# A change to a kernel

A Trainium2 kernel in Tile for eight cores. Each change is traced through the code before it is run; then its result is given, and at the end why.

## The inputs

From the reference program:

~~~python
kernel_name = 'mk_vit_tower_d1_tok_img4096_r4_a9e5e8'
~~~

The reference program's inputs, by name, type and shape, before any split over the cores:

~~~text
x: bfloat16 [32, 64, 64, 2]
L0_tok_A_abslog: bfloat16 [64, 64]
L0_tok_A_phase: bfloat16 [64, 64]
L0_attn_Wq: bfloat16 [1024, 4096]
L0_attn_Wk: bfloat16 [1024, 1024]
L0_attn_Wv: bfloat16 [1024, 1024]
L0_attn_Wo: bfloat16 [4096, 1024]
L0_ffn_gate_w: bfloat16 [8, 1024]
L0_ffn_base_w: bfloat16 [1024, 1024]
L0_ffn_base_b: bfloat16 [1024]
L0_ffn_lora_A: bfloat16 [8, 16, 1024]
L0_ffn_lora_B: bfloat16 [8, 1024, 16]
~~~

## The kernel

This version passes the check below.

~~~python
import math
import ml_dtypes
import numpy as np
from concourse import mybir
from concourse.kernels.custom_comms.mesh import (
    tile_mesh_allgather_device,
    tile_mesh_alltoall_device,
)
BF = mybir.dt.bfloat16
F32 = mybir.dt.float32
ALU = mybir.AluOpType
ACT = mybir.ActivationFunctionType
AX = mybir.AxisListType
GROUP = [list(range(8))]
CORES = ("core_a", "core_b", "hbm")
TWO_PI = 2.0 * math.pi
ROUND = 1.5 * 2.0**23
GCLAMP = 80.0
def input_shard_spec():
    return {
        "x": (None, CORES, None, None),
        "L0_tok_A_abslog": (CORES, None),
        "L0_tok_A_phase": (CORES, None),
    }
def _tables():
    p = np.arange(128)
    t = p % 64
    c = {}
    c["ident"] = np.eye(128)
    same = (p[:, None] // 64) == (p[None, :] // 64)
    tri = (t[:, None] <= t[None, :]).astype(np.float64) - (t[:, None] <= 31)
    c["tri"] = np.where(same, tri, 0.0)
    half = np.arange(64)
    inv = 1.0 / 10000.0 ** (2.0 * half / 128)
    fr = t[:, None] * inv[None, :]
    cos, sin = np.cos(fr), np.sin(fr)
    c["cosk"] = np.concatenate([cos, cos], 1)
    c["sink"] = np.concatenate([-sin, sin], 1)
    s = 1.0 / math.sqrt(128.0)
    c["cosq"] = c["cosk"] * s
    c["sinq"] = c["sink"] * s
    col = np.arange(64)
    valid = col[None, :] <= t[:, None]
    c["madd"] = np.tile(np.where(valid, 0.0, -1e30), (1, 4))
    c["m01"] = np.where(valid, 1.0, 0.0)
    c["ones"] = np.full((128, 128), 1.0 / 1024)
    names = ["ident", "tri", "cosk", "sink", "cosq", "sinq", "madd", "m01", "ones"]
    pos, at = {}, 0
    for n in names:
        pos[n] = (at, at + c[n].shape[1])
        at += c[n].shape[1]
    bf = np.concatenate([c[n] for n in names], 1).astype(ml_dtypes.bfloat16)
    mult = np.concatenate([np.arange(128), 128 * np.arange(8), 128 * np.arange(8)])
    off = np.zeros((128, 144))
    lo, hi = slice(0, 64), slice(64, 128)
    off[lo, 0:128], off[hi, 0:128] = 0.25, 0.0
    off[lo, 128:136], off[hi, 128:136] = 0.25, 0.5
    off[lo, 136:144], off[hi, 136:144] = 0.5, 0.75
    f = off.astype(np.float32)
    bd = np.zeros((8, 8, 144))
    for h in range(8):
        bd[h, h] = mult
    return bf, pos, f, bd.reshape(8, 1152).astype(ml_dtypes.bfloat16)
def kernel(tc, ins, outs):
    nc = tc.nc
    out = outs[0]
    bf_np, pos, f_np, bd_np = _tables()
    cb_d = nc.inline_tensor(bf_np, name="cb_table")
    bd_d = nc.inline_tensor(bd_np, name="bd_table")
    cf_d = nc.inline_tensor(f_np, name="cf_table")
    x_d, al_d, ph_d = ins["x"], ins["L0_tok_A_abslog"], ins["L0_tok_A_phase"]
    wq_d, wk_d, wv_d, wo_d = (ins["L0_attn_W" + n] for n in "qkvo")
    gw_d, bw_d, bb_d = ins["L0_ffn_gate_w"], ins["L0_ffn_base_w"], ins["L0_ffn_base_b"]
    la_d, lb_d = ins["L0_ffn_lora_A"], ins["L0_ffn_lora_B"]
    V, S, G, T = nc.vector, nc.scalar, nc.gpsimd, nc.tensor
    def after(inst, *earlier):
        for e in earlier:
            tc.add_manual_dep(
                inst.ins,
                e.ins.name,
                mybir.DependencyInfo(mybir.DependencyClass.NoSync, mybir.DependencyReason.DATA),
                reason="engine order",
            )
        return inst
    with tc.sbuf_pool(name="main", bufs=1) as mp, tc.psum_pool(name="ps", bufs=1) as pp:
        def bank(tag, bufs=1, dt=F32):
            return pp.tile([128, 512 if dt == F32 else 1024], dt, tag=tag, bufs=bufs, name=tag)
        mm_ps = lambda name="mm": bank("mm", 2)
        tr_ps = lambda name="tr": bank("tr", 1, BF)
        sa_ps = lambda name="sa": bank("sa")
        pt_ps = lambda name="pt": bank("pt", 1, BF)
        ot_ps = lambda name="ot": bank("ot")
        ac_ps = lambda name="ac": bank("ac", 2)
        NLE = "natural_log_exp_and_others"
        S.preload_act_table_set(NLE)
        ring = tc.sbuf_pool(name="ring", bufs=5)
        wp = ring.__enter__()
        tokp = tc.sbuf_pool(name="tokp", bufs=1)
        kp = tokp.__enter__()
        NID = 128
        cb = mp.tile([128, bf_np.shape[1]], BF, name="cb")
        al = kp.tile([8, 2, 2, 64], BF, name="al")
        bd = kp.tile([8, 1152], BF, name="bd")
        xs = kp.tile([128, 2, 128], BF, name="xs")
        cf = kp.tile([128, 144], F32, name="cf")
        for w, src in enumerate((al_d, ph_d)):
            nc.sync.dma_start(
                out=al[:, w], in_=src[:, :].unsqueeze(1).broadcast_to([8, 2, 64])
            )
        nc.scalar.dma_start(out=bd[:], in_=bd_d[:, :])
        idt = mp.tile([128, 128], BF, name="idt")
        nc.scalar.dma_start(out=idt[:], in_=cb_d[:, 0:NID])
        nc.sync.dma_start(
            out=xs[:], in_=x_d[:, :, :, :].rearrange("(a c) h n r -> (c h) a (n r)", a=2)
        )
        nc.sync.dma_start(out=cf[:], in_=cf_d[:, :])
        cst = {n: cb[:, a:b] for n, (a, b) in pos.items()}
        ident = idt[:]
        if True:
            def wchunk(src, gate=None, pool=None, tag="w"):
                w = (pool or wp).tile([128, 4096], BF, tag=tag, name=tag)
                v = w[:].rearrange("p (a n) -> p a n", a=src.shape[1])
                if gate is not None:
                    G.tensor_copy(w[0:1, 0:1], gate)
                nc.sync.dma_start(out=v, in_=src)
                return v
            rows = lambda d, n: d[n * 512 : (n + 1) * 512, :].rearrange("(k p) n -> p k n", p=128)
            cols = lambda d, n: d[:, n * 512 : (n + 1) * 512].rearrange("(k p) n -> p k n", p=128)
            bw = [wchunk(rows(bw_d, n)) for n in range(2)]
            nc.sync.dma_start(out=cb[:], in_=cb_d[:, :])
            la = kp.tile([128, 1024], BF, name="la")
            nc.sync.dma_start(out=la[:], in_=la_d[:, :, :].rearrange("e r d -> (e r) d"))
            gw = kp.tile([8, 1024], BF, name="gw")
            nc.sync.dma_start(out=gw[:], in_=gw_d[:, :])
            lb = kp.tile([128, 8, 8, 16], BF, name="lb")
            nc.sync.dma_start(out=lb[:], in_=lb_d[:, :, :].rearrange("e (p k) r -> p e k r", k=8))
            wk = [wchunk(cols(wk_d, 0))]
            lbk = kp.tile([128, 8, 8, 16], BF, name="lbk")
            G.tensor_copy(lbk[:].rearrange("p k e r -> p e k r"), lb[:])
            aps = ot_ps("aps")
            for w in range(2):
                T.matmul(
                    aps[:, 8 * w : 8 * w + 8],
                    lhsT=al[:, w].rearrange("h d n -> h (d n)"),
                    rhs=ident[0:8, 0:8],
                    start=True,
                    stop=True,
                )
            HB = ((0, 3), (3, 6), (6, 8))
            def outer(w, h0, h1, ps):
                T.matmul(
                    ps[:, 0 : (h1 - h0) * 144],
                    lhsT=al[:, w].rearrange("h d n -> h (d n)"),
                    rhs=bd[:, h0 * 144 : h1 * 144],
                    start=True,
                    stop=True,
                )
                return ps[:, 0 : (h1 - h0) * 144].rearrange("p (h k) -> p h k", k=144)
            mag_ps = [outer(0, *HB[i], p) for i, p in enumerate((ac_ps(), ac_ps(), sa_ps()))]
            ang_ps = [outer(1, *HB[i], p) for i, p in enumerate((mm_ps(), mm_ps(), pp.tile([128, 512], F32, tag="tr", name="trf")))]
            ang = kp.tile([128, 8, 144], F32, name="ang")
            rnd = kp.tile([128, 8, 144], F32, name="rnd")
            mag = kp.tile([128, 8, 144], F32, name="mag")
            tab = kp.tile([128, 8, 144], BF, name="tab")
            sm = kp.tile([128, 12, 2, 8], F32, name="sm")
            apt = kp.tile([128, 2, 8], F32, name="apt")
            s3 = lambda k: sm[:, k]
            V.tensor_copy(apt[:], aps[:, 0:16].rearrange("p (w h) -> p w h", w=2))
            V.tensor_scalar(s3(0)[:, 0], apt[:, 1], 1.0 / TWO_PI, 0.25, op0=ALU.mult, op1=ALU.add)
            V.tensor_scalar(s3(0)[:, 1], apt[:, 1], 1.0 / TWO_PI, None, op0=ALU.mult)
            V.tensor_scalar(s3(1), s3(0), ROUND, ROUND, op0=ALU.add, op1=ALU.subtract)
            V.tensor_tensor(s3(0), s3(0), s3(1), op=ALU.subtract)
            eA = kp.tile([128, 8], F32, name="eA")
            exps = [S.activation(eA[:], apt[:, 0], ACT.Exp)]
            for i, (h0, h1) in enumerate(HB):
                exps.append(S.activation(mag[:, h0:h1], mag_ps[i], ACT.Exp))
            sins = [after(S.activation(s3(2), s3(0), ACT.Sin, scale=TWO_PI), *exps)]
            for i, (h0, h1) in enumerate(HB):
                V.scalar_tensor_tensor(
                    ang[:, h0:h1],
                    ang_ps[i],
                    1.0 / TWO_PI,
                    cf[:].unsqueeze(1).broadcast_to([128, h1 - h0, 144]),
                    op0=ALU.mult,
                    op1=ALU.add,
                )
                V.tensor_scalar(rnd[:, h0:h1], ang[:, h0:h1], ROUND, ROUND, op0=ALU.add, op1=ALU.subtract)
                V.tensor_tensor(ang[:, h0:h1], ang[:, h0:h1], rnd[:, h0:h1], op=ALU.subtract)
                sins.append(after(S.activation(rnd[:, h0:h1], ang[:, h0:h1], ACT.Sin, scale=TWO_PI), *exps))
                G.tensor_tensor(tab[:, h0:h1], mag[:, h0:h1], rnd[:, h0:h1], op=ALU.mult)
            nle = after(S.preload_act_table_set(NLE), *sins)
            V.tensor_scalar(s3(3)[:, 1], s3(0)[:, 1], TWO_PI, None, op0=ALU.mult)
            V.tensor_copy(s3(3)[:, 0], apt[:, 0])
            V.tensor_tensor(s3(4), s3(3), s3(3), op=ALU.mult)
            V.tensor_tensor(s3(5)[:, 0], s3(4)[:, 0], s3(4)[:, 1], op=ALU.add)
            V.reciprocal(s3(5)[:, 1], s3(5)[:, 0])
            V.scalar_tensor_tensor(
                s3(6), s3(3), 2.0, s3(5)[:, 1].unsqueeze(1).broadcast_to([128, 2, 8]), op0=ALU.mult, op1=ALU.mult
            )
            b2 = lambda ap: ap.unsqueeze(1).broadcast_to([128, 2, 8])
            V.tensor_tensor(s3(7), s3(2), b2(eA[:]), op=ALU.mult)
            V.tensor_scalar(s3(7)[:, 0], s3(7)[:, 0], -1.0, None, op0=ALU.add)
            V.tensor_tensor(s3(8), s3(7), b2(s3(6)[:, 0]), op=ALU.mult)
            V.tensor_tensor(s3(9), s3(7), b2(s3(6)[:, 1]), op=ALU.mult)
            V.tensor_tensor(s3(10)[:, 0], s3(8)[:, 0], s3(9)[:, 1], op=ALU.add)
            V.tensor_tensor(s3(10)[:, 1], s3(8)[:, 1], s3(9)[:, 0], op=ALU.subtract)
            xd = kp.tile([128, 2, 2, 2, 64], BF, name="xd")
            for r in range(2):
                src = xs[:].rearrange("p a (n r) -> p a r n", r=2)[:, :, r, :]
                G.tensor_copy(xd[:, r], src.unsqueeze(2).broadcast_to([128, 2, 2, 64]))
            cr = bank("pt")
            for r in range(2):
                for a in range(2):
                    k = (2 * r + a) * 128
                    T.matmul(
                        cr[:, k : k + 128],
                        lhsT=xd[:, r, a].rearrange("p d n -> p (d n)"),
                        rhs=ident,
                        start=True,
                        stop=True,
                    )
            crs = kp.tile([128, 2, 8, 32], BF, name="crs")
            for r in range(2):
                S.copy(crs[:, r], cr[:, 256 * r : 256 * r + 256].rearrange("p (c h) -> p h c", h=8))
            pq = kp.tile([128, 3, 8, 2, 8], F32, name="pq")
            pab = kp.tile([128, 2, 8, 8], BF, name="pab")
            w1 = kp.tile([128, 8, 8, 32], BF, name="w1")
            w2 = kp.tile([128, 8, 8, 32], BF, name="w2")
            send = kp.tile([128, 8, 256], BF, name="send")
            sv = send[:].rearrange("p s (h j c) -> p h j s c", h=8, j=8)
            for i, (h0, h1) in enumerate(HB):
                n = h1 - h0
                t2 = tab[:, h0:h1, 128:144].rearrange("p h (w j) -> p h w j", w=2)
                dd = lambda k: s3(10)[:, k, h0:h1].unsqueeze(2).broadcast_to([128, n, 16]).rearrange("p h (w j) -> p h w j", w=2)
                V.tensor_tensor(pq[:, 0, h0:h1], t2, dd(0), op=ALU.mult)
                V.tensor_tensor(pq[:, 1, h0:h1], t2, dd(1), op=ALU.mult)
                V.tensor_tensor(pab[:, 0, h0:h1], pq[:, 0, h0:h1, 0], pq[:, 1, h0:h1, 1], op=ALU.add)
                V.tensor_tensor(pab[:, 1, h0:h1], pq[:, 0, h0:h1, 1], pq[:, 1, h0:h1, 0], op=ALU.subtract)
                for k, dst in ((0, w1), (1, w2)):
                    eng = G if i == 2 and k == 1 else V
                    eng.tensor_tensor(
                        dst[:, h0:h1],
                        crs[:, k, h0:h1].unsqueeze(2).broadcast_to([128, n, 8, 32]),
                        pab[:, k, h0:h1].unsqueeze(3).broadcast_to([128, n, 8, 32]),
                        op=ALU.mult,
                    )
            for q in range(4):
                hp = mm_ps("hp")
                for k in range(2):
                    h = 2 * q + k
                    o = hp[:, 256 * k : 256 * k + 256]
                    for i, w in enumerate((w1, w2)):
                        T.matmul(o, lhsT=tab[:, h, 0:128], rhs=w[:, h].rearrange("p j c -> p (j c)"), start=i == 0, stop=i == 1)
                    i4 = o.rearrange("p (j s c) -> p j s c", j=8, s=8)
                    (V.tensor_copy if k == 0 else S.copy)(sv[:, h], i4)
            rec = mp.tile([128, 8, 256], BF, name="rec")
            tile_mesh_alltoall_device(tc, rec[:], send[:], replica_groups=GROUP)
            rv = rec[:].rearrange("p r (h j c) -> p (r h) j c", h=8, j=8)
            rj = rec[:].rearrange("p r (h j c) -> p j (r h) c", h=8, j=8)
            stat = sa_ps("stat")
            mu, e2 = stat[:, 0:256], stat[:, 256:512]
            v3 = lambda ap: ap.rearrange("p (h c) -> p h c", c=4)
            sq = kp.tile([128, 8, 256], BF, name="sq")
            hT = mp.tile([128, 8, 4, 64], BF, name="hT")
            xT = mp.tile([128, 8, 4, 64], BF, name="xT")
            epst = mp.tile([128, 1], F32, name="epst")
            V.memset(epst[:], 1e-5)
            sqv = sq[:].rearrange("p r (h j c) -> p j (r h) c", h=8, j=8)
            S.square(sq[:, 0:3], rec[:, 0:3])
            V.tensor_tensor(sq[:, 3:8], rec[:, 3:8], rec[:, 3:8], op=ALU.mult)
            for j in range(8):
                T.matmul(v3(mu), lhsT=cst["ones"], rhs=rj[:, j], start=j == 0, stop=j == 7)
            for j in range(8):
                T.matmul(v3(e2), lhsT=cst["ones"], rhs=sqv[:, j], start=j == 0, stop=j == 7)
            mus = kp.tile([128, 2, 256], F32, name="mus")
            rstd = kp.tile([128, 256], F32, name="rstd")
            S.copy(mus[:, 0], mu)
            hc = kp.tile([128, 8, 4, 64], BF, name="hc")
            V.tensor_tensor(mus[:, 1], mus[:, 0], mus[:, 0], op=ALU.mult)
            V.tensor_tensor(mus[:, 1], e2, mus[:, 1], op=ALU.subtract)
            V.tensor_scalar(mus[:, 1], mus[:, 1], 0.0, None, op0=ALU.max)
            after(S.activation(rstd[:], mus[:, 1], ACT.Ln, bias=epst[:]), nle)
            rsb = kp.tile([128, 4, 64], BF, name="rsb")
            S.activation(rsb[:].rearrange("p c h -> p h c"), v3(rstd[:]), ACT.Exp, scale=-0.5)
            for tt in range(2):
                cs = slice(2 * tt, 2 * tt + 2)
                for j in range(0, 8, 4):
                    V.tensor_tensor(
                        hc[:, j : j + 4, cs, :].rearrange("p j c h -> p j h c"),
                        rj[:, j : j + 4, :, cs],
                        v3(mus[:, 0])[:, :, cs].unsqueeze(1).broadcast_to([128, 4, 64, 2]),
                        op=ALU.subtract,
                    )
                for j in range(0, 8, 4):
                    V.tensor_tensor(
                        xT[:, j : j + 4, cs, :],
                        hc[:, j : j + 4, cs, :],
                        rsb[:, cs, :].unsqueeze(1).broadcast_to([128, 4, 2, 64]),
                        op=ALU.mult,
                    )
            wt_ps = lambda: pp.tile([128, 1024], BF, tag="ac", bufs=2, name="wt")
            baseT = mp.tile([128, 8, 1024], BF, name="baseT")
            for i in range(2):
                for j in range(0, 8, 2):
                    t = wt_ps()
                    for k in range(2):
                        for o in range(4):
                            T.transpose(
                                t[:, (4 * k + o) * 128 : (4 * k + o) * 128 + 128],
                                bw[i][:, o, (j + k) * 128 : (j + k) * 128 + 128],
                                ident,
                            )
                    S.copy(baseT[:, j : j + 2, 512 * i : 512 * i + 512], t[:].rearrange("p (j o) -> p j o", j=2))
            laT = mp.tile([128, 8, 136], BF, name="laT")
            t = wt_ps()
            for j in range(8):
                T.transpose(t[:, j * 128 : j * 128 + 128], la[:, j * 128 : j * 128 + 128], ident)
            S.copy(laT[:, :, 0:128], t[:].rearrange("p (j e) -> p j e", j=8))
            t = wt_ps()
            for j in range(8):
                T.transpose(t[:, j * 8 : j * 8 + 8], gw[:, j * 128 : j * 128 + 128], ident[0:8, 0:8])
            S.copy(laT[:, :, 128:136], t[:, 0:64].rearrange("p (j e) -> p j e", j=8))
            lbT = mp.tile([128, 1024], BF, name="lbT")
            t = wt_ps()
            for j in range(8):
                T.transpose(t[:, j * 128 : j * 128 + 128], lbk[:, j].rearrange("p e r -> p (e r)"), ident)
            S.copy(lbT[:].rearrange("p (d k) -> p k d", k=8), t[:].rearrange("p (k d) -> p k d", k=8))
            xl = lambda j, tt: xT[:, j, 2 * tt : 2 * tt + 2, :].rearrange("p c h -> p (c h)")
            gate = rec[0:1, 0, 0:1]
            wk.append(wchunk(cols(wk_d, 1), gate))
            bias = mp.tile([128, 1024], BF, name="bias")
            wv = [wchunk(cols(wv_d, n), gate) for n in range(2)]
            nc.sync.dma_start(out=bias[:], in_=bb_d[:].unsqueeze(0).broadcast_to([128, 1024]))
            for j in range(8):
                G.tensor_copy(hT[:, j].rearrange("p c h -> p h c"), rj[:, j])
            tokp.__exit__(None, None, None)
            wop = tc.sbuf_pool(name="wop", bufs=1, reuse_waits="tile")
            wo_pool = wop.__enter__()
            workp = tc.sbuf_pool(name="workp", bufs=1, reuse_waits="tile")
            kw = workp.__enter__()
            def proj(ps, w, tt):
                for j in range(8):
                    T.matmul(ps[:], lhsT=xl(j, tt), rhs=w[:, j, :], start=j == 0, stop=j == 7)
            def bc(ap, n):
                return ap.unsqueeze(1).broadcast_to([128, n, 128])
            def rope(dst, src, cos, sin, tmp, eng):
                V.tensor_tensor(dst, src, bc(cos, 4), op=ALU.mult)
                V.tensor_tensor(
                    tmp.rearrange("p h (w d) -> p h w d", w=2),
                    src.rearrange("p h (w d) -> p h w d", w=2)[:, :, ::-1, :],
                    sin.rearrange("p (w d) -> p w d", w=2).unsqueeze(1).broadcast_to([128, 4, 2, 64]),
                    op=ALU.mult,
                )
                eng.tensor_tensor(dst, dst, tmp, op=ALU.add)
            def work(shape, dt, name, bufs=2):
                return kw.tile(shape, dt, tag=name, bufs=bufs, name=name)
            VV = mp.tile([128, 4, 1024], BF, name="VV")
            Vn = mp.tile([128, 2, 1024], BF, name="Vn")
            kT = mp.tile([128, 8, 2, 2, 128], BF, name="kT")
            eG = mp.tile([128, 2, 1024], BF, name="eG")
            for tt in range(2):
                for n in range(2):
                    ps = mm_ps("kps")
                    proj(ps, wk[n], tt)
                    p4 = ps[:].rearrange("p (h d) -> p h d", h=4)
                    nm = work([128, 4], F32, "nm", 4)
                    Z = work([128, 4], F32, "Z", 4)
                    rZ = work([128, 4], F32, "rZ", 4)
                    E = work([128, 4, 128], BF, "E", 3)
                    V.tensor_reduce(nm[:], p4, axis=AX.X, op=ALU.max, negate=True)
                    for h in range(4):
                        S.activation(E[:, h, :], p4[:, h, :], ACT.Exp, bias=nm[:, h : h + 1], accum_out=Z[:, h : h + 1])
                    kb = work([128, 4, 128], BF, "qb", 3)
                    S.copy(kb[:], p4)
                    kf = work([128, 512], F32, "kf", 1)
                    na = work([128, 512], F32, "na", 1)
                    S.activation(na[:], ps[:], ACT.Abs)
                    S.activation(na[:], na[:], ACT.Exp, scale=-1.0)
                    S.activation(kf[:], na[:], ACT.Ln, bias=1.0)
                    gg = work([128, 512], BF, "gg", 1)
                    V.scalar_tensor_tensor(gg[:], ps[:], 0.0, kf[:], op0=ALU.min, op1=ALU.subtract)
                    gp = sa_ps("gp")
                    T.matmul(gp[:], lhsT=cst["tri"], rhs=gg[:], start=True, stop=True)
                    gc = work([128, 512], F32, "gc", 1)
                    V.tensor_scalar(gc[:], gp[:], GCLAMP * 16, -GCLAMP * 16, op0=ALU.min, op1=ALU.max)
                    S.activation(eG[:, tt, n * 512 : n * 512 + 512], gc[:], ACT.Exp, scale=1.0 / 16)
                    en = work([128, 4, 128], BF, "en", 1)
                    S.activation(en[:].rearrange("p h d -> p (h d)"), gc[:], ACT.Exp, scale=-1.0 / 16)
                    V.reciprocal(rZ[:], Z[:])
                    kt = work([128, 8, 128], BF, "qr", 3)
                    tmp = work([128, 4, 128], BF, "tmp", 2)
                    b4 = lambda ap, n: ap.unsqueeze(2).broadcast_to([128, 4, n])
                    G.tensor_tensor(E[:], E[:], b4(rZ[:], 128), op=ALU.mult)
                    V.tensor_tensor(kt[:, 4:8, :], E[:], en[:], op=ALU.mult)
                    rope(kt[:, 0:4, :], kb[:], cst["cosk"], cst["sink"], tmp[:], G)
                    t = tr_ps()
                    for h in range(8):
                        T.transpose(t[:, h * 128 : h * 128 + 128], kt[:, h, :], ident)
                    V.tensor_copy(
                        kT[:, 4 * n : 4 * n + 4, :, tt, :],
                        t[:].rearrange("p (w h s) -> p h w s", w=2, h=4),
                    )
                for n in range(2):
                    ps = mm_ps("vps")
                    proj(ps, wv[n], tt)
                    S.copy(Vn[:, tt, n * 512 : n * 512 + 512], ps[:])
                for c in range(2):
                    for d in range(2):
                        nc.scalar.dma_start(
                            out=VV[64 * d : 64 * d + 64, 2 * tt + c, :],
                            in_=Vn[64 * c : 64 * c + 64, tt, :],
                        )
            oT = mp.tile([128, 32, 2, 64], BF, name="oT")
            wo = []
            acc0 = [ac_ps(), ac_ps()]
            def resid(acc, tt):
                for n in range(2):
                    for j in range(4):
                        T.matmul(
                            acc[n][:, j * 128 : j * 128 + 128],
                            lhsT=hT[:, 4 * n + j, 2 * tt : 2 * tt + 2, :].rearrange("p c h -> p (c h)"),
                            rhs=ident,
                            start=j == 0,
                            stop=False,
                            skip_group_check=True,
                        )
            def outproj(acc, o, g):
                for k in range(4):
                    for n in range(2):
                        T.matmul(
                            acc[n][:],
                            lhsT=o[:, k].rearrange("p c t -> p (c t)"),
                            rhs=wo[g][:, k, n * 512 : n * 512 + 512],
                            start=False,
                            stop=g == 7 and k == 3,
                            skip_group_check=True,
                        )
            resid(acc0, 0)
            for g in range(8):
                wq = wchunk(cols(wq_d, g), gate if g < 2 else None)
                wo.append(wchunk(rows(wo_d, g), gate if g < 2 else None, wo_pool, "wo%d" % g))
                for tt in range(2):
                    ps = mm_ps("qps")
                    proj(ps, wq, tt)
                    p4 = ps[:].rearrange("p (h d) -> p h d", h=4)
                    nm = work([128, 4], F32, "nm", 4)
                    Z = work([128, 4], F32, "Z", 4)
                    rZ = work([128, 4], F32, "rZ", 4)
                    E = work([128, 4, 128], BF, "E", 3)
                    V.tensor_reduce(nm[:], p4, axis=AX.X, op=ALU.max, negate=True)
                    for h in range(4):
                        S.activation(E[:, h, :], p4[:, h, :], ACT.Exp, bias=nm[:, h : h + 1], accum_out=Z[:, h : h + 1])
                    qb = work([128, 4, 128], BF, "qb", 3)
                    S.copy(qb[:], p4)
                    V.reciprocal(rZ[:], Z[:])
                    qr = work([128, 8, 128], BF, "qr", 3)
                    tmp = work([128, 4, 128], BF, "tmp", 2)
                    G.tensor_tensor(E[:], E[:], b4(rZ[:], 128), op=ALU.mult)
                    V.tensor_tensor(
                        qr[:, 4:8, :], E[:], bc(eG[:, tt, g * 128 : g * 128 + 128], 4), op=ALU.mult
                    )
                    rope(qr[:, 0:4, :], qb[:], cst["cosq"], cst["sinq"], tmp[:], G)
                    t = tr_ps()
                    for h in range(8):
                        T.transpose(t[:, h * 128 : h * 128 + 128], qr[:, h, :], ident)
                    qT = work([128, 2, 2, 4, 64], BF, "qT", 2)
                    t5 = t[:].rearrange("p (w h c s) -> p w c h s", w=2, h=4, c=2)
                    for w in range(2):
                        V.tensor_copy(qT[:, w], t5[:, w])
                    sa = sa_ps()
                    T.matmul(sa[:, 0:256], lhsT=ident, rhs=cst["madd"], start=True, stop=False, skip_group_check=True)
                    for w in range(2):
                        for c in range(2):
                            for pr in range(2):
                                k = w * 256 + (c * 2 + pr) * 64
                                T.matmul(
                                    sa[:, k : k + 64],
                                    lhsT=qT[:, w, c, 2 * pr : 2 * pr + 2, :].rearrange("p h s -> p (h s)"),
                                    rhs=kT[:, g, w, tt, 64 * c : 64 * c + 64],
                                    start=False,
                                    stop=True,
                                    skip_group_check=True,
                                )
                    s4 = sa[:, 0:256].rearrange("p (k s) -> p k s", k=4)
                    a4 = sa[:, 256:512].rearrange("p (k s) -> p k s", k=4)
                    ns = work([128, 4], F32, "ns", 4)
                    Zs = work([128, 4], F32, "Zs", 4)
                    rs = work([128, 4], F32, "rs", 4)
                    P = work([128, 4, 2, 64], BF, "P", 2)
                    V.tensor_reduce(ns[:], s4, axis=AX.X, op=ALU.max, negate=True)
                    for k in range(4):
                        S.activation(P[:, k, 0, :], s4[:, k, :], ACT.Exp, bias=ns[:, k : k + 1], accum_out=Zs[:, k : k + 1])
                    V.scalar_tensor_tensor(
                        P[:, :, 1, :], a4, 3e38, cst["m01"].unsqueeze(1).broadcast_to([128, 4, 64]), op0=ALU.min, op1=ALU.mult
                    )
                    V.reciprocal(rs[:], Zs[:])
                    G.tensor_tensor(P[:, :, 0, :], P[:, :, 0, :], b4(rs[:], 64), op=ALU.mult)
                    pt = pt_ps()
                    for k in range(4):
                        T.transpose(pt[:, k * 128 : k * 128 + 128], P[:, k].rearrange("p w s -> p (w s)"), ident)
                    PT = work([128, 4, 128], BF, "PT", 2)
                    V.tensor_copy(PT[:].rearrange("p k s -> p (k s)"), pt[:, 0:512])
                    ot = ot_ps()
                    for c in range(2):
                        T.matmul(
                            ot[:, c * 256 : c * 256 + 256],
                            lhsT=VV[:, 2 * tt + c, g * 128 : g * 128 + 128],
                            rhs=PT[:, 2 * c : 2 * c + 2, :].rearrange("p k s -> p (k s)"),
                            start=True,
                            stop=True,
                        )
                    ov = work([128, 4, 2, 64], BF, "ov", 3)[:] if tt == 0 else oT[:, 4 * g : 4 * g + 4]
                    S.mul(
                        ov.rearrange("p h c t -> p c h t"),
                        ot[:].rearrange("p (c h t) -> p c h t", c=2, h=4),
                        0.5,
                    )
                    if tt == 0:
                        outproj(acc0, ov, g)
            workp.__exit__(None, None, None)
            workp = tc.sbuf_pool(name="workf", bufs=1, reuse_waits="tile")
            kw = workp.__enter__()
            h2 = kw.tile([128, 2, 1024], F32, name="h2")
            x2T = kw.tile([128, 2, 8, 128], BF, name="x2T")
            for tt in range(2):
                if tt == 0:
                    acc = acc0
                else:
                    acc = [mm_ps(), mm_ps()]
                    resid(acc, 1)
                    for g in range(8):
                        outproj(acc, oT[:, 4 * g : 4 * g + 4], g)
                st = work([128, 2, 6], F32, "st", 2)
                for n in range(2):
                    V.bn_stats(st[:, n, :], acc[n][:])
                mv = work([128, 2], F32, "mv", 2)
                V.bn_aggr(mv[:], st[:])
                rs2 = work([128, 2], F32, "rs2", 2)
                S.activation(rs2[:, 0:1], mv[:, 1:2], ACT.Ln, bias=epst[:])
                S.activation(rs2[:, 0:1], rs2[:, 0:1], ACT.Exp, scale=-0.5)
                x2 = work([128, 1024], BF, "x2", 2)
                for n in range(2):
                    V.tensor_scalar(
                        x2[:, n * 512 : n * 512 + 512], acc[n][:], mv[:, 0:1], rs2[:, 0:1], op0=ALU.subtract, op1=ALU.mult
                    )
                    V.tensor_tensor(
                        h2[:, tt, n * 512 : n * 512 + 512], acc[n][:], bias[:, n * 512 : n * 512 + 512], op=ALU.add
                    )
                t = tr_ps()
                for j in range(8):
                    T.transpose(t[:, j * 128 : j * 128 + 128], x2[:, j * 128 : j * 128 + 128], ident)
                S.copy(x2T[:, tt].rearrange("p j t -> p (j t)"), t[:])
        if True:
            for tt in range(2):
                lw = ot_ps("lw")
                for j in range(8):
                    T.matmul(lw[:, 0:136], lhsT=x2T[:, tt, j, :], rhs=laT[:, j, :], start=j == 0, stop=j == 7)
                lg = work([128, 8], F32, "lg", 2)
                V.tensor_copy(lg[:], lw[:, 128:136])
                m8 = work([128, 8], F32, "m8", 2)
                V.max(m8[:], lg[:])
                sel = work([128, 8], F32, "sel", 2)
                V.tensor_scalar(sel[:], lg[:], m8[:, 1:2], None, op0=ALU.is_ge)
                nmx = work([128, 2], F32, "nmx", 2)
                V.tensor_scalar(nmx[:, 0:1], m8[:, 0:1], -1.0, None, op0=ALU.mult)
                ex = work([128, 8], F32, "ex", 2)
                S.activation(ex[:], lg[:], ACT.Exp, bias=nmx[:, 0:1])
                wz = work([128, 8], F32, "wz", 2)
                V.tensor_tensor(wz[:], ex[:], sel[:], op=ALU.mult)
                V.reduce_sum(nmx[:, 1:2], wz[:], axis=AX.X)
                V.reciprocal(nmx[:, 0:1], nmx[:, 1:2])
                V.tensor_scalar(wz[:], wz[:], nmx[:, 0:1], 2.0, op0=ALU.mult, op1=ALU.mult)
                low = work([128, 8, 16], BF, "low", 2)
                V.tensor_tensor(
                    low[:], lw[:, 0:128].rearrange("p (e r) -> p e r", e=8), wz[:].unsqueeze(2).broadcast_to([128, 8, 16]), op=ALU.mult
                )
                t = pt_ps()
                T.transpose(t[:, 0:128], low[:].rearrange("p e r -> p (e r)"), ident)
                lowT = work([128, 128], BF, "lowT", 2)
                V.tensor_copy(lowT[:], t[:, 0:128])
                fo = work([128, 1024], BF, "fo", 2)
                acc = [ac_ps(), ac_ps()] if tt == 0 else [mm_ps(), mm_ps()]
                for n in range(2):
                    for j in range(8):
                        T.matmul(
                            acc[n][:], lhsT=x2T[:, tt, j, :], rhs=baseT[:, j, n * 512 : n * 512 + 512], start=j == 0, stop=False
                        )
                    T.matmul(acc[n][:], lhsT=lowT[:], rhs=lbT[:, n * 512 : n * 512 + 512], start=False, stop=True)
                    V.tensor_tensor(
                        fo[:, n * 512 : n * 512 + 512], acc[n][:], h2[:, tt, n * 512 : n * 512 + 512], op=ALU.add
                    )
                for n in range(2):
                    every = wp.tile([128, 8, 512], BF, tag="w", name="every")
                    tile_mesh_allgather_device(
                        tc, every[:], fo[:, n * 512 : n * 512 + 512], "R p f -> S p R f", replica_groups=GROUP
                    )
                    nc.sync.dma_start(
                        out=out[:, :, n * 512 : n * 512 + 512].rearrange("(r t c) h d -> t (c h) r d", r=8, t=2)[tt],
                        in_=every[:],
                    )
        workp.__exit__(None, None, None)
        wop.__exit__(None, None, None)
        ring.__exit__(None, None, None)
~~~

## The check

Each version is built for the chip and then run in the instruction-level simulator with its race detector on. The run must end, and the outputs must be finite and agree with the reference within bounds. A version can fail by a data race, a semaphore race, a deadlock, NaN or inf, wrong values, a read of memory that it has not written, or a refusal by the build. The simulator fills memory that was never written with NaN and refuses most reads of bytes that still belong to an earlier tile. Tile gives a tile its slot at its first write; tiles of one tag take their slots in the order in which the code first writes them, while other ready work may be reordered; a deadlock over slots is found when the kernel is built.

## Change 1, to the kernel above

~~~diff
--- before.py
+++ after.py
@@ -327,9 +327,8 @@
             S.copy(lbT[:].rearrange("p (d k) -> p k d", k=8), t[:].rearrange("p (k d) -> p k d", k=8))
             xl = lambda j, tt: xT[:, j, 2 * tt : 2 * tt + 2, :].rearrange("p c h -> p (c h)")
             gate = rec[0:1, 0, 0:1]
-            wk.append(wchunk(cols(wk_d, 1), gate))
             bias = mp.tile([128, 1024], BF, name="bias")
-            wv = [wchunk(cols(wv_d, n), gate) for n in range(2)]
+            wv = [wchunk(cols(wv_d, 0), gate)]
             nc.sync.dma_start(out=bias[:], in_=bb_d[:].unsqueeze(0).broadcast_to([128, 1024]))
             for j in range(8):
                 G.tensor_copy(hT[:, j].rearrange("p c h -> p h c"), rj[:, j])
@@ -354,31 +353,36 @@
                 eng.tensor_tensor(dst, dst, tmp, op=ALU.add)
             def work(shape, dt, name, bufs=2):
                 return kw.tile(shape, dt, tag=name, bufs=bufs, name=name)
-            VV = mp.tile([128, 4, 1024], BF, name="VV")
             Vn = mp.tile([128, 2, 1024], BF, name="Vn")
             kT = mp.tile([128, 8, 2, 2, 128], BF, name="kT")
             eG = mp.tile([128, 2, 1024], BF, name="eG")
-            for tt in range(2):
-                for n in range(2):
+            b4 = lambda ap, n: ap.unsqueeze(2).broadcast_to([128, 4, n])
+            def feature_softmax(ps):
+                qb = work([128, 4, 128], BF, "qb", 4)
+                S.copy(qb[:].rearrange("p h d -> p (h d)"), ps[:])
+                nm = work([128, 4], F32, "nm", 4)
+                Z = work([128, 4], F32, "Z", 4)
+                rZ = work([128, 4], F32, "rZ", 4)
+                E = work([128, 4, 128], BF, "E", 3)
+                V.tensor_reduce(nm[:], qb[:], axis=AX.X, op=ALU.max, negate=True)
+                for h in range(4):
+                    S.activation(E[:, h, :], qb[:, h, :], ACT.Exp, bias=nm[:, h : h + 1], accum_out=Z[:, h : h + 1])
+                V.reciprocal(rZ[:], Z[:])
+                G.tensor_tensor(E[:], E[:], b4(rZ[:], 128), op=ALU.mult)
+                return qb, E
+            def keys(n, tr):
+                for tt in range(2):
                     ps = mm_ps("kps")
                     proj(ps, wk[n], tt)
-                    p4 = ps[:].rearrange("p (h d) -> p h d", h=4)
-                    nm = work([128, 4], F32, "nm", 4)
-                    Z = work([128, 4], F32, "Z", 4)
-                    rZ = work([128, 4], F32, "rZ", 4)
-                    E = work([128, 4, 128], BF, "E", 3)
-                    V.tensor_reduce(nm[:], p4, axis=AX.X, op=ALU.max, negate=True)
-                    for h in range(4):
-                        S.activation(E[:, h, :], p4[:, h, :], ACT.Exp, bias=nm[:, h : h + 1], accum_out=Z[:, h : h + 1])
-                    kb = work([128, 4, 128], BF, "qb", 3)
-                    S.copy(kb[:], p4)
+                    kb, E = feature_softmax(ps)
+                    kb2 = kb[:].rearrange("p h d -> p (h d)")
                     kf = work([128, 512], F32, "kf", 1)
                     na = work([128, 512], F32, "na", 1)
-                    S.activation(na[:], ps[:], ACT.Abs)
+                    S.activation(na[:], kb2, ACT.Abs)
                     S.activation(na[:], na[:], ACT.Exp, scale=-1.0)
                     S.activation(kf[:], na[:], ACT.Ln, bias=1.0)
                     gg = work([128, 512], BF, "gg", 1)
-                    V.scalar_tensor_tensor(gg[:], ps[:], 0.0, kf[:], op0=ALU.min, op1=ALU.subtract)
+                    V.scalar_tensor_tensor(gg[:], kb2, 0.0, kf[:], op0=ALU.min, op1=ALU.subtract)
                     gp = sa_ps("gp")
                     T.matmul(gp[:], lhsT=cst["tri"], rhs=gg[:], start=True, stop=True)
                     gc = work([128, 512], F32, "gc", 1)
@@ -386,30 +390,24 @@
                     S.activation(eG[:, tt, n * 512 : n * 512 + 512], gc[:], ACT.Exp, scale=1.0 / 16)
                     en = work([128, 4, 128], BF, "en", 1)
                     S.activation(en[:].rearrange("p h d -> p (h d)"), gc[:], ACT.Exp, scale=-1.0 / 16)
-                    V.reciprocal(rZ[:], Z[:])
                     kt = work([128, 8, 128], BF, "qr", 3)
                     tmp = work([128, 4, 128], BF, "tmp", 2)
-                    b4 = lambda ap, n: ap.unsqueeze(2).broadcast_to([128, 4, n])
-                    G.tensor_tensor(E[:], E[:], b4(rZ[:], 128), op=ALU.mult)
                     V.tensor_tensor(kt[:, 4:8, :], E[:], en[:], op=ALU.mult)
                     rope(kt[:, 0:4, :], kb[:], cst["cosk"], cst["sink"], tmp[:], G)
-                    t = tr_ps()
+                    t = tr()
                     for h in range(8):
                         T.transpose(t[:, h * 128 : h * 128 + 128], kt[:, h, :], ident)
                     V.tensor_copy(
                         kT[:, 4 * n : 4 * n + 4, :, tt, :],
                         t[:].rearrange("p (w h s) -> p h w s", w=2, h=4),
                     )
-                for n in range(2):
+            def values(n):
+                for tt in range(2):
                     ps = mm_ps("vps")
                     proj(ps, wv[n], tt)
                     S.copy(Vn[:, tt, n * 512 : n * 512 + 512], ps[:])
-                for c in range(2):
-                    for d in range(2):
-                        nc.scalar.dma_start(
-                            out=VV[64 * d : 64 * d + 64, 2 * tt + c, :],
-                            in_=Vn[64 * c : 64 * c + 64, tt, :],
-                        )
+            keys(0, wt_ps)
+            values(0)
             oT = mp.tile([128, 32, 2, 64], BF, name="oT")
             wo = []
             acc0 = [ac_ps(), ac_ps()]
@@ -437,25 +435,20 @@
                         )
             resid(acc0, 0)
             for g in range(8):
-                wq = wchunk(cols(wq_d, g), gate if g < 2 else None)
+                if g == 2:
+                    keys(1, tr_ps)
+                    values(1)
+                wq = wchunk(cols(wq_d, g), gate if g < 3 else None)
+                if g == 0:
+                    wk.append(wchunk(cols(wk_d, 1), gate))
+                    wv.append(wchunk(cols(wv_d, 1), gate))
                 wo.append(wchunk(rows(wo_d, g), gate if g < 2 else None, wo_pool, "wo%d" % g))
                 for tt in range(2):
                     ps = mm_ps("qps")
                     proj(ps, wq, tt)
-                    p4 = ps[:].rearrange("p (h d) -> p h d", h=4)
-                    nm = work([128, 4], F32, "nm", 4)
-                    Z = work([128, 4], F32, "Z", 4)
-                    rZ = work([128, 4], F32, "rZ", 4)
-                    E = work([128, 4, 128], BF, "E", 3)
-                    V.tensor_reduce(nm[:], p4, axis=AX.X, op=ALU.max, negate=True)
-                    for h in range(4):
-                        S.activation(E[:, h, :], p4[:, h, :], ACT.Exp, bias=nm[:, h : h + 1], accum_out=Z[:, h : h + 1])
-                    qb = work([128, 4, 128], BF, "qb", 3)
-                    S.copy(qb[:], p4)
-                    V.reciprocal(rZ[:], Z[:])
+                    qb, E = feature_softmax(ps)
                     qr = work([128, 8, 128], BF, "qr", 3)
                     tmp = work([128, 4, 128], BF, "tmp", 2)
-                    G.tensor_tensor(E[:], E[:], b4(rZ[:], 128), op=ALU.mult)
                     V.tensor_tensor(
                         qr[:, 4:8, :], E[:], bc(eG[:, tt, g * 128 : g * 128 + 128], 4), op=ALU.mult
                     )
@@ -472,7 +465,7 @@
                     for w in range(2):
                         for c in range(2):
                             for pr in range(2):
-                                k = w * 256 + (c * 2 + pr) * 64
+                                k = w * 256 + (pr * 2 + c) * 64
                                 T.matmul(
                                     sa[:, k : k + 64],
                                     lhsT=qT[:, w, c, 2 * pr : 2 * pr + 2, :].rearrange("p h s -> p (h s)"),
@@ -486,26 +479,30 @@
                     ns = work([128, 4], F32, "ns", 4)
                     Zs = work([128, 4], F32, "Zs", 4)
                     rs = work([128, 4], F32, "rs", 4)
-                    P = work([128, 4, 2, 64], BF, "P", 2)
+                    P = work([128, 4, 64], BF, "P", 2)
+                    M = work([128, 4, 64], BF, "M", 2)
                     V.tensor_reduce(ns[:], s4, axis=AX.X, op=ALU.max, negate=True)
                     for k in range(4):
-                        S.activation(P[:, k, 0, :], s4[:, k, :], ACT.Exp, bias=ns[:, k : k + 1], accum_out=Zs[:, k : k + 1])
+                        S.activation(P[:, k, :], s4[:, k, :], ACT.Exp, bias=ns[:, k : k + 1], accum_out=Zs[:, k : k + 1])
                     V.scalar_tensor_tensor(
-                        P[:, :, 1, :], a4, 3e38, cst["m01"].unsqueeze(1).broadcast_to([128, 4, 64]), op0=ALU.min, op1=ALU.mult
+                        M[:], a4, 3e38, cst["m01"].unsqueeze(1).broadcast_to([128, 4, 64]), op0=ALU.min, op1=ALU.mult
                     )
                     V.reciprocal(rs[:], Zs[:])
-                    G.tensor_tensor(P[:, :, 0, :], P[:, :, 0, :], b4(rs[:], 64), op=ALU.mult)
+                    G.tensor_tensor(P[:], P[:], b4(rs[:], 64), op=ALU.mult)
+                    V.tensor_tensor(M[:], M[:], P[:], op=ALU.add)
                     pt = pt_ps()
-                    for k in range(4):
-                        T.transpose(pt[:, k * 128 : k * 128 + 128], P[:, k].rearrange("p w s -> p (w s)"), ident)
-                    PT = work([128, 4, 128], BF, "PT", 2)
-                    V.tensor_copy(PT[:].rearrange("p k s -> p (k s)"), pt[:, 0:512])
+                    for pr in range(2):
+                        T.transpose(
+                            pt[:, pr * 128 : pr * 128 + 128], M[:, 2 * pr : 2 * pr + 2].rearrange("p c s -> p (c s)"), ident
+                        )
+                    MT = work([128, 256], BF, "MT", 2)
+                    V.tensor_copy(MT[:], pt[:, 0:256])
                     ot = ot_ps()
                     for c in range(2):
                         T.matmul(
                             ot[:, c * 256 : c * 256 + 256],
-                            lhsT=VV[:, 2 * tt + c, g * 128 : g * 128 + 128],
-                            rhs=PT[:, 2 * c : 2 * c + 2, :].rearrange("p k s -> p (k s)"),
+                            lhsT=Vn[64 * c : 64 * c + 64, tt, g * 128 : g * 128 + 128],
+                            rhs=MT[64 * c : 64 * c + 64, :],
                             start=True,
                             stop=True,
                         )
@@ -550,8 +547,6 @@
                 for j in range(8):
                     T.transpose(t[:, j * 128 : j * 128 + 128], x2[:, j * 128 : j * 128 + 128], ident)
                 S.copy(x2T[:, tt].rearrange("p j t -> p (j t)"), t[:])
-        if True:
-            for tt in range(2):
                 lw = ot_ps("lw")
                 for j in range(8):
                     T.matmul(lw[:, 0:136], lhsT=x2T[:, tt, j, :], rhs=laT[:, j, :], start=j == 0, stop=j == 7)
~~~

### Trace

1. The diff, hunk by hunk.
 - Ring tag `w` (5 slots): only `wv[0]` is loaded before the pools change; `wk[1]` and `wv[1]` move into the loop at `g == 0`.
 - `VV` and its DMAs go. `feature_softmax` copies the projection to bf16 `qb` (now 4 bufs), then takes max and Exp from it.
 - `keys(n, tr)` and `values(n)` replace the tt loop; `keys(0, wt_ps)` transposes into tag `ac`, `keys(1, tr_ps)` into `tr`.
 - At `g == 2`, `keys(1)` and `values(1)` run; `wq` is gated for `g < 3`.
 - Score columns become `w * 256 + (pr * 2 + c) * 64`.
 - `P` is split into `P` and `M`, which are added; two transposes fill `pt[:, 0:256]`, copied to `MT`.
 - The value matmul reads `Vn[64 * c : 64 * c + 64, ...]` and `MT[64 * c : 64 * c + 64, :]`, writing bank `ot`.
 - The second tt loop is merged into the first, so `lw` and the rest follow `x2T` per tt.

2. Does the new order of `w` tiles lock the ring? First writes: bw0 slot 0, bw1 slot 1, wk0 slot 2, wv0 slot 3, wq0 slot 4, wk1 slot 0, wv1 slot 1, wq1 slot 2, wq2 slot 3, wq3 slot 4. wk1 and wv1 need bw0 and bw1 released, which the `baseT` transposes do earlier. wq1 needs wk0, last read in `keys(0)`; wq2 needs wv0, last read in `values(0)`; wq3 needs wq0, read at g = 0. wq7 takes slot 3 after wq2. Every release precedes its claimant in the code. `wk[1]` is appended at g = 0 and indexed at g = 2, so the list access is in range.

3. Are K, eG and V written before they are read? For g = 0..3 the loop reads `kT[:, g]`, `eG[..., g*128]` and `Vn[..., g*128]`, all in half n = 0, written by `keys(0)` and `values(0)` for both tt. For g = 4 the columns begin at 512, written at g = 2. g = 7 ends at column 1024. Closed by those indices.

4. PSUM slots: mm 2, tr 1, sa 1, pt 1, ot 1, ac 2 make eight banks. `keys(0, wt_ps)` takes two `ac` tiles, each freed by its `V.tensor_copy` into `kT`, before `acc0` is first written by `resid`. `keys(1, tr_ps)` avoids `ac` while `acc0` is open. No second start reaches the `acc0` banks, so the running sum survives.

5. Does the column reordering keep values right? In `s4` and `a4`, k = pr*2 + c. The mask and `m01` are the same for every k. `M[:, 2*pr : 2*pr+2]` flattens as (c s), 128 columns; the transpose puts key c*64+s on partitions and (head in pair, query) on columns pr*128 onward. `MT[64c:64c+64, :]` therefore has 256 columns ordered (4 heads, 64 queries) for chunk c. `xl` orders tokens (c h), so Vn partitions 64c..64c+63 are chunk c. `ot` is viewed as `(c h t)`, which agrees. Adding softmax and linear weights before V equals the earlier stacked K = 128 product, apart from bf16 rounding.

6. Operand legality of the new ops. `V.tensor_tensor(M[:], M[:], P[:])` has two SBUF inputs, both starting at partition 0. The Pool multiply on `P` touches only SBUF. The reduce and Exp now read SBUF `qb`, written by `S.copy` under the name that is returned. The transposes write bf16 to bf16 `pt`, 128 contiguous columns each. `MT` copies exactly the 256 written columns. No unwritten bytes there.

7. Do the two value matmuls get along? For tt = 0, g = 0: c = 0 uses `lhsT` and `rhs` on partitions 0..63, so K = 64 at row position 0; output `ot[:, 0:256]`, 128 partitions. c = 1 uses partitions 64..127, K = 64 at row position 64; output `ot[:, 256:512]`. 256 fp32 columns are 1024 bytes, so both outputs lie in the one 2 KiB bank of `ot`, across all four quadrants. These are different row tiles of the array. The previous version read all 128 partitions of `VV` and `PT` for both c, hence a single row position.

8. Is queue order between them enough? The Trainium skill's page on TensorE says matmuls slicing operands at distinct row groups run concurrently, with starts about 4 ns apart, and that such LDWEIGHTS is pulled ahead. Its PSUM page says different row tiles may not access the same bank at the same time, that software must synchronise them, and that two such writes raise a collision even though ends keep program order. Disjoint columns do not help, since the unit is bank and quadrant.

9. Does any line place an ordering between c = 0 and c = 1? The loop body is a bare `T.matmul` with nothing between iterations; no reader of `ot` comes before `S.mul`, after both. Tile gives two TensorE instructions only queue order on a bank, explicitly insufficient across row tiles. Both are 256 columns long, so the streams can overlap almost wholly. The pair occurs 16 times (8 g by 2 tt). This one does not close.

10. Do the start flags add anything? Each value matmul is its own group with start and stop, so clearing bits at c = 1 loses no partial sum of c = 0. The fault is only the simultaneous access.

11. The merged tail: at tt = 0 the fresh `ac` pair waits for `acc0`'s last reads by `V.tensor_scalar` and the `h2` add, both earlier in the code. At tt = 1 `mm` is used twice in turn, likewise released first. `x2T[:, tt]`, `h2[:, tt]`, `laT`, `lbT` are all written before use. The gathers keep their order. Space: `VV` frees 8 KiB per partition, while one extra `qb` buffer adds 1 KiB and P/M/MT together do not grow.

12. Weighing: ring, slots, indices and values hold. The unresolved place is the pair of row tiles at rows 0 and 64 writing bank `ot` with no ordering, met on the first g of the main loop. The forecast is a PSUM bank conflict, reported as a data race.

Verdict before the run: it fails with a data race (chance of passing: 8 in 100).

### Result

The version failed with a data race.

~~~text
concourse.bass_interp.WorkerRaceCondition: Worker process crashed during simulation: 1 (exit code 1), 2 (exit code 1), 3 (exit code 1), 4 (exit code 1), 5 (exit code 1), 6 (exit code 1), 7 (exit code 1), 8 (exit code 1)
Worker 1 raised bass_rust.PsumBankConflict: PSUM bank conflict (core 0): PE WRITE(ot_658) and the earlier PE WRITE(ot_658) both use PSUM bank 0, partitions 0-31, and nothing orders them: the earlier instruction is PE instruction #560 and engine PE is only synchronized with PE instructions through #550. PSUM collision: two Tensor Engine matmuls from different row tiles (stationary operands at SBUF partitions 0 and 64, tiling mode 64x128) write the same PSUM bank quadrant (partitions 0-127 and 0-127) without ordering. The PE array runs different row tiles of one tiling mode concurrently; on trn2 [cut]
Prior Instruction I-659 :  PE Matmult wait:S[DVE_88]>=102 out=[dt.float32@ot_658_set:[[512, 128], [1, 256]]] in=[dt.bfloat16@MT_656_set:[[256, 64], [1, 256]], dt.bfloat16@Vn_439_set:[[2048, 64], [1, 128]]] start_tensor_calc=True stop_tensor_calc=True tile_size=(64, 128) tile_position=(0, 0) ldweights=False  layer=timed_kernel
Current Instruction I-660 :  PE Matmult out=[dt.float32@ot_658_set+256:[[512, 128], [1, 256]]] in=[dt.bfloat16@MT_656_set+16384:[[256, 64], [1, 256]], dt.bfloat16@Vn_439_set+131072:[[2048, 64], [1, 128]]] start_tensor_calc=True stop_tensor_calc=True tile_size=(64, 128) tile_position=(64, 0) ldweights=False  update:S[PE_88]+=3 layer=timed_kernel
Prior Instruction Traceback:
File "kernel.py", line 502, in kernel
T.matmul(
Current Instruction Traceback:
File "kernel.py", line 502, in kernel
~~~

## Trying a fix

Step 9 of the trace found this fault: I-659 (#560) and I-660 are its c = 0 and c = 1 matmuls, stationary at partitions 0 and 64, both in `ot_658`. Here each row tile can be given its own bank; tag `pt` is already drained into `MT` and can hold c = 1.

~~~diff
--- before.py
+++ after.py
@@ -498,8 +498,8 @@
                     MT = work([128, 256], BF, "MT", 2)
                     V.tensor_copy(MT[:], pt[:, 0:256])
-                    ot = ot_ps()
+                    ot = [ot_ps(), bank("pt")]
                     for c in range(2):
                         T.matmul(
-                            ot[:, c * 256 : c * 256 + 256],
+                            ot[c][:, 0:256],
                             lhsT=Vn[64 * c : 64 * c + 64, tt, g * 128 : g * 128 + 128],
                             rhs=MT[64 * c : 64 * c + 64, :],
@@ -508,9 +508,10 @@
                         )
                     ov = work([128, 4, 2, 64], BF, "ov", 3)[:] if tt == 0 else oT[:, 4 * g : 4 * g + 4]
-                    S.mul(
-                        ov.rearrange("p h c t -> p c h t"),
-                        ot[:].rearrange("p (c h t) -> p c h t", c=2, h=4),
-                        0.5,
-                    )
+                    for c in range(2):
+                        S.mul(
+                            ov[:, :, c, :],
+                            ot[c][:, 0:256].rearrange("p (h t) -> p h t", h=4),
+                            0.5,
+                        )
                     if tt == 0:
                         outproj(acc0, ov, g)
~~~

The two row tiles now write different banks, and the total stays at eight. The fp32 `pt` tile waits only for the copy into `MT`, which its matmul needs anyway; both `S.mul` calls precede the next `pt` and `ot` tiles, so no slot cycle arises. Each call fills one chunk of `ov`. The remaining risk is a fault in the merged tail, or bf16 rounding, that the early stop hid; neither weighs much. Chance of passing: 87 in 100.

The patched version passed the check.

The pass bears out the cause and cures the fault: the two row tiles no longer share a bank, though the patched version was not run on a chip. No order was added between the two matmuls. The patch adds one wait: the next round's transposes into tag `pt` now wait for the `S.mul` of c = 1.

## Why change 1 failed

The rule is in the Trainium skill's PSUM page: different row tiles may not access one bank quadrant at once, and software must order them. The older kernel read all 128 partitions of `VV` and `PT` in both trips, so there was a single row tile and queue order was enough. On a chip such a pair does harm: the page measured error 1004 at four or more fp32 columns (this kernel on a chip: not run).

The trace in hindsight. The forecast of the trace was right: steps 7, 8 and 9 decided it and hold. The counts of eight banks, 16 pairs and 1024 bytes per output also hold. The patched version keeps the ring order, the placing of keys and values, the new column order and the merged tail, so its pass agrees with what steps 2, 3, 4, 5 and 11 concluded about them. The bank total stays at eight, because c = 1 borrows a tag that the loop had already finished reading.

To carry over. When a change cuts a matmul's contraction into partition slices such as `64 * c : 64 * c + 64`, check that unordered matmuls at different row positions never write the same quadrant of one PSUM bank, even where their columns are disjoint.
